# A change to a kernel

A Trainium2 kernel in raw Bass. Each change is traced through the code before it is run; then its result is given, and at the end why.

## The kernel

This version passes the check below. Parts that the changes do not touch are left out, as marked.

~~~python
import concourse.bass as bass
from concourse import mybir
from contextlib import ExitStack
def early_fusion_kernel(nc: bass.Bass, patches, txt, convT, conv_bias, cls, pos, inT, dw_w, dw_b, xpT, dtT, dt_b,
                        a_logs, d_skip, outT, router_w, router_b, w1, w2, w3, out):
    f32, bf16, u32, i32 = mybir.dt.float32, mybir.dt.bfloat16, mybir.dt.uint32, mybir.dt.int32
    ALU, ACT, AX = mybir.AluOpType, mybir.ActivationFunctionType, mybir.AxisListType
    B = patches.shape[0]
    KC = patches.shape[2]
    NPOS = patches.shape[3]
    NTXT = txt.shape[1]
    D = txt.shape[2]
    DH = D // 2
    L = NPOS + NTXT
    J = outT.shape[1]
    NS = a_logs.shape[2]
    RANK = (dtT.shape[0] - 64) if dtT.shape[0] > 64 else dtT.shape[0]
    E = router_w.shape[2]
    HID = w1.shape[3]
# ... lines 20 to 22 left out
    ROWS = [(NPOS + 1) // 2, NPOS // 2, NTXT]
    OFF = [0, ROWS[0], NPOS]
    R0 = ROWS[0]
    NT = (T + 127) // 128
    NX = (NT * 128 - E) // 128 + E
# ... lines 28 to 33 left out
    with top:
        def sem(name):
            return top.enter_context(nc.semaphore(name))
        def sb(stack, name, shape, dt=f32):
            return stack.enter_context(nc.sbuf_tensor(name, shape, dt))
        def ps(stack, name, shape):
            return stack.enter_context(nc.psum_tensor(name, shape, f32))
        ident = sb(top, "ident", [128, 128])
# ... lines 42 to 48 left out
        xn = [sb(s1, f"xn{p}", [R0, 3, D]) for p in range(2)]
# ... lines 50 to 54 left out
        emb_ps = ps(ps1, "emb_ps", [128, 2, 2, 512])
        tr_ps = ps(ps1, "tr_ps", [128, 2, 2, 512])
        s1.close()
# ... lines 58 to 63 stand in the diff
        xpT_s = sb(s2, "xpT_s", [128, J, xpT.shape[2]])
        dtT_s = sb(s2, "dtT_s", [dtT.shape[0], J * 128])
        outT_s = sb(s2, "outT_s", [128, J, D])
        dww = sb(s2, "dww", [128, J, 3])
        dwb = sb(s2, "dwb", [128, J])
        dtb = sb(s2, "dtb", [128, 2 * J])
        alog = sb(s2, "alog", [128, 2 * J, NS])
        a_neg = sb(s2, "a_neg", [128, 2 * J, NS])
        dsk = sb(s2, "dsk", [128, 2 * J])
        dsum = sb(s2, "dsum", [128, J])
        diag_d = sb(s2, "diag_d", [128, J, 128])
# ... lines 75 to 80 stand in the diff
        dt_in = sb(s2, "dt_in", [dtT.shape[0], L])
        bcf = sb(s2, "bcf", [96, 2, L])
        rest1 = sb(s2, "rest1", [96, L])
        mid = sb(s2, "mid", [96, L], bf16)
        bcs = [sb(s2, f"bcs{p}", [96, 2, L], bf16) for p in range(2)]
        absx = sb(s2, "absx", [128, J, L])
        relx = sb(s2, "relx", [128, J, L])
        delta = sb(s2, "delta", [128, 2, J, L])
        du = [sb(s2, f"du{p}", [128, 2, J, L]) for p in range(2)]
# ... lines 90 to 95 stand in the diff
        y_ps = ps(ps2, "y_ps", [128, J, 512])
        misc = ps(ps2, "misc", [128, 512])
        s2.close()
# ... lines 99 to 102 left out
        w3_s = sb(s3, "w3_s", [128, HC, E, D])
# ... lines 104 to 166 left out
        set2 = sem("set2")
        pads = sem("pads")
        hx_in = [sem(f"hx_in{p}") for p in range(2)]
# ... lines 170 to 177 stand in the diff
        bcf_ok = sem("bcf_ok")
        split = sem("split")
# ... lines 180 to 190 stand in the diff
        zero_ok = sem("zero_ok")
        zero_out = sem("zero_out")
        H1_PARTS = [(0, NT // 4), (NT // 4, NT // 2), (NT // 2, NT)]
# ... lines 194 to 224 left out
        W2_DMAS = 9
        W3_DMAS = 3
        ROUTE_LT = NB + 3
# ... lines 228 to 251 stand in the diff
            return isinstance(i, int) and i == 0
        def is_last(i):
            return isinstance(i, int) and i == B - 1
        def front_uses():
            return [(n, kind, j, k) for n, (_, _, kind, j, k) in enumerate(USES) if kind != "o"]
        def t_of(t, n):
            return not isinstance(t, int) or 0 <= t < n
# ... lines 259 to 268 left out
        def expert_schedule(eng, step):
            for t in range(4):
                step(t, t % 2, t // 2)
            last = NX // 2 - 1
# ... lines 273 to 278 left out
        def _(sp):
# ... lines 280 to 286 left out
            sp.dma_start(posb[0:ROWS[1], 1, :], pos[R0:NPOS]).then_inc(w1_in, 16)
            sp.dma_start(emb_bias[1:R0, 0, :], conv_bias[0:R0 - 1]).then_inc(w1_in, 16)
            sp.dma_start(emb_bias[0:1, 0, :], cls).then_inc(w1_in, 16)
            sp.dma_start(emb_bias[0:ROWS[1], 1, :], conv_bias[0:ROWS[1]]).then_inc(w1_in, 16)
# ... lines 291 to 317 left out
            sp.dma_start(sorted_x.rearrange("(t p) d -> p t d", p=128),
                         zero_s[:, :].unsqueeze(1).to_broadcast([128, NX, D])).then_inc(zero_out, 16)
# ... lines 320 to 323 left out
            def load_res(i, p):
                sp.dma_start(hres[p][:, :, :].rearrange("r t d -> r (t d)"), h0_d[i]).then_inc(hres_in[p], 16)
            def store_h1(i, p, count):
                sp.wait_ge(misc_free, count)
                for t in range(3):
                    sp.dma_start(h1_d[bass.ds(L * i + OFF[t], ROWS[t])], hres[p][0:ROWS[t], t, :])\
                      .then_inc(h1_out[p], 16)
# ... lines 331 to 343 stand in the diff
            body(2, 0, 1)
            if B > 4:
                with sp.Fori(1, B // 2 - 1) as g:
# ... lines 347 to 356 stand in the diff
                sp.dma_start(d, src).then_inc(wr_in, 16)
            h1_v = h1_d.rearrange("(t p) d -> p t d", p=128)
            for n, (a, b) in enumerate(H1_PARTS):
                sp.dma_start(xn2[:, a:b, :], h1_v[:, a:b, :]).then_inc(h1_in[n], 16)
            for dst, src in ((w1_s, w1), (w2_s, w2), (w3_s, w3)):
                d = dst[tuple(slice(None) for _ in dst.shape)]
# ... lines 363 to 389 left out
        def _(gp):
            gp.memset(zero_s[:, :], 0.0).then_inc(zero_ok, 1)
            gp.memset(ident[:, :], 0.0).then_inc(gp_set, 1)
# ... lines 393 to 400 left out
            gp.memset(sel[:, :, :], 0.0).then_inc(gp_set, 1)
            for part in range(3):
                gp.wait_ge(gp_set, 3 + part)
                gp.affine_select(out=sel[:, :, :], in_=sel[:, :, :], compare_op=ALU.not_equal, fill=1.0,
                                 base=-32 * part, pattern=[[-1, 2 * NS], [0, 128]], channel_multiplier=1)\
                  .then_inc(gp_set, 1)
# ... lines 407 to 414 stand in the diff
                gp.tensor_tensor(hi, bcf[32:64, k, :], hi, ALU.subtract).then_inc(split, 1)
                gp.wait_ge(split, base + 2)
                gp.tensor_tensor(lo, rest1[64:96, :], mid[64:96, :], ALU.subtract).then_inc(split, 1)
                gp.wait_ge(split, base + 4)
            def delta_du(i, k, p):
                gp.wait_ge(sp_ln, 2 * i + k + 1)
                if not is_first(i):
                    gp.wait_ge(da_ok, 3 * (4 * (i - 1) + 2 * k + 2))
                gp.tensor_tensor(delta[:, k, :, :], relx[:, :, :], absx[:, :, :], ALU.add).then_inc(delta_ok, 1)
# ... lines 424 to 442 stand in the diff
            gp.affine_select(out=tri[:, :], in_=ones[:, :], compare_op=ALU.is_gt, fill=0.0, base=0,
                             pattern=[[1, 128]], channel_multiplier=-1).then_inc(gp_set, 1)
            gp.iota(start_f[:, :], pattern=[[128, NX]], base=0, channel_multiplier=0,
                    allow_small_or_imprecise_dtypes=True).then_inc(gp_set, 1)
            gp.iota(prio[:, :], pattern=[[-1, E]], base=E, channel_multiplier=0,
# ... lines 448 to 462 left out
        def _(act):
            def ln1(i, p, g):
# ... lines 465 to 469 left out
                act.activation(hnT[p][:, :, :], tr_ps[0:DH, p, :, 0:L], ACT.Copy).then_inc(hnT_ok, 1)
# ... lines 471 to 478 left out
            def take(i, n, kind, j, k, p):
                count = use_count(i, n)
                nxt = 0 if i is None else i + 1
                act.wait_ge(misc_full, count + 1)
                if kind == "x":
# ... lines 484 to 490 stand in the diff
                    act.activation(z_s[p][:, j, :], misc[:, 0:L], ACT.Copy).then_inc(misc_free, 1)
                elif kind == "dt":
                    act.activation(dt_in[:, :], misc[0:dtT.shape[0], 0:L], ACT.Copy).then_inc(misc_free, 1)
                elif kind == "bc":
                    if i is not None:
# ... lines 496 to 502 stand in the diff
                    if j == 0 and not (i is None and k == 0):
                        act.wait_ge(delta_ok, 2 * nxt + k)
                    b = dtb[:, J * k + j:J * k + j + 1]
                    act.activation(absx[:, j, :], misc[:, 0:L], ACT.Abs, bias=b).then_inc(sp_exp, 1)
                    act.activation(relx[:, j, :], misc[:, 0:L], ACT.Relu, bias=b).then_inc(misc_free, 1)
                    if j == 2:
                        c = 4 * (2 * nxt + k)
                        act.wait_ge(sp_exp, c + 3)
                        act.activation(absx[:, :, :], absx[:, :, :], ACT.Exp, scale=-1.0).then_inc(sp_exp, 1)
                        act.wait_ge(sp_exp, c + 4)
# ... lines 513 to 519 stand in the diff
                act.activation(u_s[:, :, :], xc[:, :, :], ACT.Silu).then_inc(u_ok, 1)
                act.preload_act_table_set("natural_log_exp_and_others")
            def exps(i, unit, items):
                k, half = unit // 2, unit % 2
                v = unit % 2
                V = 4 * i + unit
                for m in items:
                    j, n = m // HN, m % HN
                    if n == 0:
                        act.wait_ge(delta_ok, 2 * i + k + 1)
                        if not (isinstance(V, int) and V < 2):
                            act.wait_ge(scan_ok, 3 * (V - 2) + j + 1)
                    a = a_neg[:, J * k + j, half * HN + n:half * HN + n + 1]
# ... lines 533 to 555 stand in the diff
            if B > 2:
                with act.Fori(0, B // 2 - 1) as g:
# ... lines 558 to 563 stand in the diff
                act.wait_ge(tr2_ok, t + 1)
                if not (isinstance(t, int) and t < 2):
                    act.wait_ge(lg_ok, t - 1)
                act.activation(x2T[p][:, :, :], tr3[0:DH, p, 0:256].rearrange("p (a b) -> p a b", a=2),
                               ACT.Copy).then_inc(x2T_ok, 1)
# ... lines 569 to 571 left out
            def xsT_copy(t, p):
# ... lines 573 to 575 left out
                act.activation(xsT[p][:, :, :], tr3[0:DH, p, 0:256].rearrange("p (a b) -> p a b", a=2),
                               ACT.Copy).then_inc(xsT_ok, 1)
# ... lines 578 to 595 left out
        def _(pe):
            def embed(i, p, g):
# ... lines 598 to 600 left out
                for t in range(2):
                    for c in range(KC):
                        mm = pe.matmul(emb_ps[0:ROWS[t], p, t, 0:D], xt[p][:, c, OFF[t]:OFF[t] + ROWS[t]],
                                       convT_s[:, c, :], start=(c == 0), stop=(c == KC - 1))
                mm.then_inc(emb_mm, 1)
            def transpose1(i, p):
# ... lines 607 to 609 left out
                for t in range(3):
                    for h in range(2):
                        mm = pe.transpose(tr_ps[0:DH, p, h, OFF[t]:OFF[t] + ROWS[t]],
                                          xn[p][0:ROWS[t], t, DH * h:DH * h + DH], ident[0:ROWS[t], 0:ROWS[t]])
                mm.then_inc(tr_ok, 1)
# ... lines 615 to 625 left out
            with pe.Fori(1, B // 2 - 1) as g:
                embed_pair(2 * g, g)
            transpose1(B - 1, 1)
            def put(i, n, kind, j, k, p, g):
                count = use_count(i, n)
                nxt = 0 if i is None else i + 1
# ... lines 632 to 638 stand in the diff
                        mm = pe.matmul(misc[:, 0:L], inT_s[:, h, c0:c0 + 128], hx[p][:, h, :],
                                       start=(h == 0), stop=(h == 1))
                elif kind == "dt" or kind == "bc":
                    if kind == "dt":
                        pe.wait_ge(u_ok, nxt + 1)
                        c0, m = 192, dtT.shape[0]
                    else:
                        c0, m = 96 * k, 96
                    for jj in range(J):
                        mm = pe.matmul(misc[0:m, 0:L], xpT_s[:, jj, c0:c0 + m], u_s[:, jj, :],
                                       start=(jj == 0), stop=(jj == J - 1))
                elif kind == "p":
# ... lines 651 to 725 stand in the diff
                    pe.wait_ge(xn2_ok, t + 1)
                    if not (isinstance(t, int) and t < 2):
                        pe.wait_ge(x2T_ok, t - 1)
                    for h in range(2):
                        mm = pe.transpose(tr3[0:DH, p, 128 * h:128 * h + 128],
                                          xn2[:, bass.ds(t, 1), DH * h:DH * h + DH].rearrange("p o d -> p (o d)"),
                                          ident[:, :])
                    mm.then_inc(tr2_ok, 1)
                if t_of(t - 1, NT):
                    pe.wait_ge(x2T_ok, t)
                    b, c = (t - 1) // TB, (t - 1) % TB
                    for h in range(2):
                        mm = pe.matmul(lg_ps[:, b, E * c:E * c + E], x2T[1 - p][:, h, :], rw_s[:, h, :],
                                       start=(h == 0), stop=(h == 1), skip_group_check=True)
                    mm.then_inc(lg_ok, 1)
# ... lines 741 to 745 left out
            for ops, out_ps in ((tri, [lg_ps[:, n, :] for n in range(2)]), (ones, [b[:, :] for b in cnt_ps])):
                for n in range(NB):
                    a, b = 512 * n, min(512 * n + 512, NT * E)
                    mm = pe.matmul(out_ps[n][:, 0:b - a], ops[:, :], oh[:, a:b], start=True, stop=True)
            mm.then_inc(rank_ok, 1)
# ... lines 751 to 753 left out
            def transpose_x(t, p, g):
# ... lines 755 to 757 left out
                for h in range(2):
                    mm = pe.transpose(tr3[0:DH, p, 128 * h:128 * h + 128], xs[p][:, DH * h:DH * h + DH], ident[:, :])
                mm.then_inc(xsT_ps, 1)
            def expert(t, p, g):
                if t_in(t):
# ... lines 763 to 766 left out
                    for n, w in enumerate((w1_s, w2_s)):
                        for h in range(2):
                            mm = pe.matmul(up_ps[:, p, n, :], xsT[p][:, h, :],
                                           w[:, h, bass.ds(e, 1), :].rearrange("p o h -> p (o h)"),
                                           start=(h == 0), stop=(h == 1))
                    mm.then_inc(up_ok, 1)
                if t_in(t + 2):
                    transpose_x(t + 2, p, g + 1)
                if t_in(t - 1):
# ... lines 776 to 778 left out
                    for c in range(HC):
                        mm = pe.transpose(at_ps[:, 128 * c:128 * c + 128], act_s[1 - p][:, 128 * c:128 * c + 128],
                                          ident[:, :])
                    mm.then_inc(actT_ps, 1)
                if t_in(t - 2):
# ... lines 784 to 787 left out
                    for c in range(HC):
                        mm = pe.matmul(dn_ps[:, 0:D], actT[p][:, c, :],
                                       w3_s[:, c, bass.ds(e, 1), :].rearrange("p o h -> p (o h)"),
                                       start=(c == 0), stop=(c == HC - 1))
                    mm.then_inc(dn_ok, 1)
# ... lines 793 to 797 left out
        def _(dve):
# ... lines 799 to 806 left out
            def embed(i, p, g):
# ... lines 808 to 821 left out
                dve.tensor_tensor(total, me, mo, ALU.add).then_inc(st_chain, 1)
                dve.tensor_tensor(diff, me, mo, ALU.subtract).then_inc(st_chain, 1)
                dve.tensor_tensor(sq, se, so, ALU.add).then_inc(st_chain, 1)
                dve.wait_ge(st_chain, 11 * i + 6)
                dve.tensor_scalar(mean, total, 0.5, None, ALU.mult).then_inc(st_chain, 1)
                dve.tensor_tensor(diff, diff, diff, ALU.mult).then_inc(st_chain, 1)
                dve.tensor_scalar(var, sq, 1.0 / D, EPS, ALU.mult, ALU.add).then_inc(st_chain, 1)
                dve.wait_ge(st_chain, 11 * i + 9)
                dve.scalar_tensor_tensor(var, diff, 0.25, var, ALU.mult, ALU.add).then_inc(st_chain, 1)
# ... lines 831 to 847 left out
            dve.tensor_scalar(a_neg[:, :, :], a_neg[:, :, :], -1.0, None, ALU.mult).then_inc(set2, 1)
            dve.tensor_tensor(dsum[:, :], dsk[:, 0:J], dsk[:, J:2 * J], ALU.add).then_inc(set2, 1)
            dve.wait_ge(set2, 3)
            dve.wait_ge(gp_set, 2)
# ... lines 852 to 933 stand in the diff
                    dve.bn_stats(bst2[:, bass.ds(t, 1), :].rearrange("p o s -> p (o s)"),
                                 xn2[:, bass.ds(t, 1), :].rearrange("p o d -> p (o d)")).then_inc(ln2, 1)
# ... lines 936 to 956 left out
            done = [0]
            def step(ins):
                ins.then_inc(route, 1)
                done[0] += 1
                dve.wait_ge(route, done[0])
# ... lines 962 to 1007 left out
            def expert(t, p, g):
                if t_in(t):
# ... lines 1010 to 1012 left out
                    dve.tensor_tensor(act_s[p][:, :], g1[p][:, :], up_ps[:, p, 1, :], ALU.mult).then_inc(act_ok, 1)
                if t_in(t - 2):
# ... lines 1015 to 1017 left out
                    dve.tensor_copy(ys[p][:, :], dn_ps[:, 0:D]).then_inc(ys_ok, 1)
# ... lines 1019 to 1021 left out
            with dve.Fori(0, NT) as t:
                x = xn2[:, bass.ds(t, 1), :].rearrange("p o d -> p (o d)")
                dve.scalar_tensor_tensor(x, yr[:, bass.ds(t, 1), :].rearrange("p o d -> p (o d)"),
                                         prob[:, bass.ds(t, 1)], x, ALU.mult, ALU.add).then_inc(fin_ok, 1)
_INS = ["patches", "txt", "convT", "conv_bias", "cls", "pos", "inT", "dw_w", "dw_b", "xpT", "dtT", "dt_b", "a_logs",
        "d_skip", "outT", "router_w", "router_b", "w1", "w2", "w3"]
def kernel(x, txt, L0_tok_conv_w, L0_tok_conv_b, L0_tok_cls_token, L0_tok_pos_emb, L0_attn_in_proj_w, L0_attn_conv_w,
# ... lines 1029 to 1033 left out
    B, C, H, W = x.shape
    D, _, P, _ = L0_tok_conv_w.shape
    n = H // P
    DH, J = D // 2, L0_attn_out_proj_w.shape[1] // 128
    R = L0_attn_dt_proj_w.shape[2]
    S = L0_attn_A_logs.shape[1]
    E, _, HID = L0_ffn_w1.shape
# ... lines 1041 to 1079 left out
    L = n * n + 1 + txt.shape[1]
# ... lines 1081 to 1084 left out
~~~

## The check

Each version is built for the chip and then run in the instruction-level simulator with its race detector on. The run must end, and the outputs must be finite and agree with the reference within bounds. A version can fail by a data race, a semaphore race, a deadlock, NaN or inf, wrong values, a read of memory that it has not written, or a refusal by the build. The simulator fills memory that was never written with NaN and refuses most reads of bytes that still belong to an earlier tile.

## Change 1, to the kernel above

~~~diff
--- before.py
+++ after.py
@@ -58,6 +58,8 @@
         ps1.close()
         HN = NS // 2
         PAIRS = HN // 2
+        DP = PAIRS - 1
+        ND = J * DP
         RING = 6
         s2 = ExitStack()
         inT_s = sb(s2, "inT_s", [DH, 2, 2 * J * 128])
@@ -75,6 +77,7 @@
         sel = sb(s2, "sel", [96, 2 * NS, 128], bf16)
         hx = [sb(s2, f"hx{p}", [DH, 2, L]) for p in range(2)]
         hres = [sb(s2, f"hres{p}", [R0, 3, D]) for p in range(2)]
+        xraw = sb(s2, "xraw", [128, J, L])
         xc = sb(s2, "xc", [128, J, L])
         u_s = sb(s2, "u_s", [128, J, L])
         z_s = [sb(s2, f"z_s{p}", [128, J, L]) for p in range(2)]
@@ -90,6 +93,9 @@
         dA = [sb(s2, f"dA{v}", [128, J, HN, L + 1]) for v in range(2)]
         h_s = sb(s2, "h_s", [128, J, HN, L + 1])
         hc = sb(s2, "hc", [128, RING, 2, L])
+        gb = sb(s2, "gb", [128, 2, L])
+        gc = sb(s2, "gc", [128, 2, L])
+        hcg = sb(s2, "hcg", [128, J, 2, L])
         yg = sb(s2, "yg", [128, J, L])
         ps2 = ExitStack()
         bc_ps = ps(ps2, "bc_ps", [128, 2, 2, 512])
@@ -170,8 +176,8 @@
         hres_in = [sem(f"hres_in{p}") for p in range(2)]
         misc_full = sem("misc_full")
         misc_free = sem("misc_free")
-        xc_mid = sem("xc_mid")
         xc_left = sem("xc_left")
+        xc_ok = sem("xc_ok")
         u_ok = sem("u_ok")
         sp_exp = sem("sp_exp")
         sp_ln = sem("sp_ln")
@@ -180,11 +186,16 @@
         delta_ok = sem("delta_ok")
         du_ok = sem("du_ok")
         bc_full = sem("bc_full")
+        g_full = sem("g_full")
+        g_ready = sem("g_ready")
         dbu = sem("dbu")
+        dbu_g = sem("dbu_g")
         da_ok = sem("da_ok")
         scan_ok = sem("scan_ok")
         hc_full = sem("hc_full")
         hc_free = sem("hc_free")
+        hcg_full = sem("hcg_full")
+        hcg_free = sem("hcg_free")
         skip_ok = sem("skip_ok")
         gated = sem("gated")
         h1_out = [sem(f"h1_out{p}") for p in range(2)]
@@ -228,24 +239,32 @@
         ROUTE_HOT = NB + 5
         ROUTE_ALL = ROUTE_HOT + 2 + 2 * NB + 1 + E + 3 + 2 + 5 + E + 1
         block = top.enter_context(nc.Block())
-        USES = [(0, 3, "o", 0, 0), (0, 3, "o", 1, 0), (0, 3, "o", 2, 0),
-                (1, 2, "z", 0, 0), (1, 3, "z", 1, 0), (1, 3, "z", 2, 0),
-                (1, 3, "x", 0, 0), (1, 3, "x", 1, 0), (1, 3, "x", 2, 0),
-                (2, 2, "dt", 0, 0), (2, 3, "bc", 0, 0), (2, 3, "bc", 0, 1),
-                (2, 3, "p", 0, 0), (2, 3, "p", 1, 0), (2, 3, "p", 2, 0),
-                (3, 3, "p", 0, 1), (3, 3, "p", 1, 1), (3, 3, "p", 2, 1)]
-        SUMS = [(5, 3), (6, 2), (7, 2), (8, 2), (9, 2), (10, 1)]
+        USES = [(0, "d", "x", 0, 0), (0, "d", "x", 1, 0), (0, "d", "x", 2, 0),
+                (1, "a", "o", 0, 0), (1, "b", "o", 1, 0), (1, "c", "o", 2, 0), (1, "d", "z", 0, 0),
+                (2, "a", "dt", 0, 0), (2, "b", "bc", 0, 0), (2, "c", "bc", 0, 1),
+                (2, "d", "p", 0, 0), (2, "d", "p", 1, 0), (2, "d", "p", 2, 0),
+                (3, "a", "z", 1, 0), (3, "b", "z", 2, 0),
+                (3, "c", "p", 0, 1), (3, "d", "p", 1, 1), (3, "d", "p", 2, 1)]
+        O_LAST, BC0, Z_LAST = 5, 8, 14
+        SUMS = [("d", 0), ("g", 0), ("d", 1), ("d", 2), ("g", 1), ("d", 3), ("g", 2)]
+        SUMS += [("d", n) for n in range(4, ND)]
         NO = 3
         NF = len(USES) - NO
         def use_count(i, n):
+            o_before = sum(1 for u in USES[:n] if u[2] == "o")
+            if i is None:
+                return n - o_before
+            if is_first(i):
+                return NF + n - o_before
+            if is_last(i):
+                return NF + len(USES) * i - NO + o_before
             if isinstance(i, int) and i == B:
-                return use_count(B - 1, NO) + n
-            return n - NO if i is None else NF + len(USES) * i - NO + n
-        LAST_USES = use_count(B - 1, NO)
-        def uses_at(i, unit, step):
+                return NF + len(USES) * (B - 1) + n
+            return NF + len(USES) * i - NO + n
+        def uses_at(i, unit, place):
             found = []
             for n, (a, b, kind, j, k) in enumerate(USES):
-                if (a, b) == (unit, step) and not (is_first(i) if kind == "o" else is_last(i)):
+                if (a, b) == (unit, place) and not (is_first(i) if kind == "o" else is_last(i)):
                     found.append((n, kind, j, k))
             return found
         def is_first(i):
@@ -331,13 +350,14 @@
             def body(i, p, g):
                 if not is_last(i):
                     if not is_first(i):
-                        sp.wait_ge(misc_full, use_count(i - 1, 8) + 1)
+                        first = isinstance(i, int) and i == 1
+                        sp.wait_ge(misc_full, use_count(None if first else i - 2, Z_LAST) + 1)
                     load_hx(i + 1, 1 - p)
                 if not (isinstance(i, int) and i < 2):
                     sp.wait_ge(h1_out[p], 48 * g)
                 load_res(i, p)
                 if not is_first(i):
-                    store_h1(i - 1, 1 - p, use_count(i, NO))
+                    store_h1(i - 1, 1 - p, use_count(i, O_LAST) + 1)
             load_hx(0, 0)
             body(0, 0, 0)
             body(1, 1, 0)
@@ -347,10 +367,10 @@
                     body(2 * g + 1, 1, g)
                     body(2 * g + 2, 0, g + 1)
             body(B - 1, 1, B // 2 - 1)
-            store_h1(B - 1, 1, LAST_USES + NO)
+            store_h1(B - 1, 1, use_count(B, NO))
             for p in range(2):
                 sp.wait_ge(h1_out[p], 48 * (B // 2))
-            sp.wait_ge(misc_free, LAST_USES + NO)
+            sp.wait_ge(misc_free, use_count(B, NO))
             sp.wait_ge(zero_out, 32 if PADDED else 16)
             for dst, src in ((rw_s, router_w), (rb_s, router_b)):
                 d = dst[tuple(slice(None) for _ in dst.shape)]
@@ -407,8 +427,8 @@
             for buf in (dA[0], dA[1], h_s):
                 gp.memset(buf[:, :, :, 0:1], 0.0).then_inc(pads, 1)
             def split_bc(i, k, p):
-                base = 4 * (2 * i + k)
-                gp.wait_ge(misc_free, use_count(None if is_first(i) else i - 1, 10 + k) + 1)
+                base = 4 * (2 * (0 if i is None else i + 1) + k)
+                gp.wait_ge(misc_free, use_count(i, BC0 + k) + 1)
                 hi, lo = bcs[p][32:64, k, :], bcs[p][64:96, k, :]
                 gp.tensor_tensor(rest1[64:96, :], bcf[64:96, k, :], lo, ALU.subtract).then_inc(split, 1)
                 gp.tensor_tensor(mid[64:96, :], bcf[64:96, k, :], lo, ALU.subtract).then_inc(split, 1)
@@ -424,19 +444,51 @@
                 gp.wait_ge(delta_ok, 2 * i + k + 1)
                 gp.wait_ge(u_ok, i + 1)
                 if not (isinstance(i, int) and i < 2):
-                    gp.wait_ge(dbu, 3 * PAIRS * 4 * (i - 1))
+                    gp.wait_ge(dbu, ND * 4 * (i - 1))
+                    gp.wait_ge(dbu_g, J * 4 * (i - 1))
                 gp.tensor_tensor(du[p][:, k, :, :], delta[:, k, :, :], u_s[:, :, :], ALU.mult).then_inc(du_ok, 1)
+            def times_b(i, unit, p):
+                k, U = unit // 2, 4 * i + unit
+                gp.wait_ge(g_ready, 2 * U + 1)
+                gp.wait_ge(du_ok, 2 * i + k + 1)
+                for j in range(J):
+                    if not (isinstance(U, int) and U == 0):
+                        gp.wait_ge(hcg_full, J * (U - 1) + j + 1)
+                    gp.tensor_tensor(h_s[:, j, 0:2, 1:L + 1], gb[:, :, :],
+                                     du[p][:, k, j:j + 1, :].to_broadcast([128, 2, L]), ALU.mult).then_inc(dbu_g, 1)
+            def times_c(i, unit):
+                U = 4 * i + unit
+                gp.wait_ge(g_ready, 2 * U + 2)
+                for j in range(J):
+                    gp.wait_ge(scan_ok, J * U + j + 1)
+                    if not (isinstance(U, int) and U == 0):
+                        gp.wait_ge(hcg_free, J * (U - 1) + j + 1)
+                    gp.tensor_tensor(hcg[:, j, :, :], h_s[:, j, 0:2, 1:L + 1], gc[:, :, :], ALU.mult)\
+                      .then_inc(hcg_full, 1)
             def body(i, p):
-                for k in range(2):
-                    split_bc(i, k, p)
-                for k in range(2):
-                    delta_du(i, k, p)
+                for unit in range(4):
+                    if unit == 3 and not is_last(i):
+                        delta_du(i + 1, 0, 1 - p)
+                    times_c(i, unit)
+                    if unit < 3:
+                        times_b(i, unit + 1, p)
+                    elif not is_last(i):
+                        times_b(i + 1, 0, 1 - p)
+                        delta_du(i + 1, 1, 1 - p)
+                    if unit == 2 and not is_last(i):
+                        for k in range(2):
+                            split_bc(i, k, 1 - p)
+            for k in range(2):
+                split_bc(None, k, 0)
+            delta_du(0, 0, 0)
+            times_b(0, 0, 0)
+            delta_du(0, 1, 0)
             body(0, 0)
-            body(1, 1)
             if B > 2:
-                with gp.Fori(1, B // 2) as g:
-                    body(2 * g, 0)
+                with gp.Fori(0, B // 2 - 1) as g:
                     body(2 * g + 1, 1)
+                    body(2 * g + 2, 0)
+            body(B - 1, 1)
             gp.wait_ge(h1_in[0], 16)
             gp.memset(ones[:, :], 1.0).then_inc(gp_set, 1)
             gp.wait_ge(gp_set, 7)
@@ -484,7 +536,10 @@
                     if i is not None:
                         act.wait_ge(u_ok, nxt)
                     act.activation(xc[:, j, :], misc[:, 0:L], ACT.Identity, bias=dwb[:, j:j + 1],
-                                   scale=dww[:, j, 1:2]).then_inc(xc_mid, 1)
+                                   scale=dww[:, j, 1:2])
+                    act.activation(xraw[:, j, :], misc[:, 0:L], ACT.Copy).then_inc(misc_free, 1)
+                elif kind == "o":
+                    act.activation(hres[p][0:ROWS[j], j, :], misc[0:ROWS[j], 0:D], ACT.Copy).then_inc(misc_free, 1)
                 elif kind == "z":
                     if j == 0 and i is not None and not is_first(i):
                         act.wait_ge(gated, 3 * i)
@@ -496,7 +551,8 @@
                         act.wait_ge(split, 4 * (2 * (nxt - 1) + k + 1))
                     act.activation(bcf[:, k, :], misc[0:96, 0:L], ACT.Copy).then_inc(bcf_ok, 1)
                     if i is not None and not is_first(i):
-                        act.wait_ge(bc_full, 8 * 4 * (nxt - 1))
+                        act.wait_ge(bc_full, 2 * DP * 4 * (nxt - 1))
+                        act.wait_ge(g_full, 2 * 4 * (nxt - 1))
                     act.wait_ge(bcf_ok, 2 * nxt + k + 1)
                     act.activation(bcs[p][:, k, :], misc[0:96, 0:L], ACT.Copy).then_inc(misc_free, 1)
                 elif kind == "p":
@@ -513,7 +569,7 @@
                         act.wait_ge(misc_free, count + 1)
                         act.activation(absx[:, :, :], absx[:, :, :], ACT.Ln, bias=1.0).then_inc(sp_ln, 1)
             def silu(nxt, i):
-                act.wait_ge(misc_free, use_count(i, 8) + 1)
+                act.wait_ge(xc_ok, J * nxt + J)
                 if i is not None:
                     act.wait_ge(skip_ok, nxt)
                     act.wait_ge(du_ok, 2 * nxt)
@@ -533,23 +589,41 @@
                     e = act.activation(dA[v][:, j, n, 1:L + 1], delta[:, k, j, :], ACT.Exp, scale=a)
                     if n == HN - 1:
                         e.then_inc(da_ok, 1)
+            def copy_b(U):
+                act.wait_ge(g_full, 2 * U + 1)
+                if not (isinstance(U, int) and U == 0):
+                    act.wait_ge(dbu_g, J * U)
+                act.activation(gb[:, :, :], bc_ps[:, 1, :, 0:L], ACT.Copy).then_inc(g_ready, 1)
+            def copy_c(U):
+                act.wait_ge(g_full, 2 * U + 2)
+                if not (isinstance(U, int) and U == 0):
+                    act.wait_ge(hcg_full, J * U)
+                act.activation(gc[:, :, :], bc_ps[:, 1, :, 0:L], ACT.Copy).then_inc(g_ready, 1)
             def body(i, p):
                 for unit in range(4):
-                    for step in range(8):
-                        if (unit, step) == (2, 0) and not is_last(i):
+                    after, at = (i, unit + 1) if unit < 3 else (i + 1, 0)
+                    none = unit == 3 and is_last(i)
+                    items = [] if none else list(range(J * HN))
+                    def some(n):
+                        exps(after, at, items[:n])
+                        del items[:n]
+                    for place in "abcd":
+                        for n, kind, j, k in uses_at(i, unit, place):
+                            take(i, n, kind, j, k, 1 - p)
+                            if unit < 3:
+                                some(2)
+                        if place == "a":
+                            copy_c(4 * i + unit)
+                        if place == "b" and not none:
+                            copy_b(4 * i + unit + 1)
+                        if place == "c" and unit == 1 and not is_last(i):
                             silu(i + 1, i)
-                        items = range(3 * step, 3 * step + 3)
-                        if unit < 3:
-                            exps(i, unit + 1, items)
-                        elif not is_last(i):
-                            exps(i + 1, 0, items)
-                        for n, kind, j, k in uses_at(i, unit, step):
-                            if kind != "o":
-                                take(i, n, kind, j, k, 1 - p)
+                    some(J * HN)
             for n, kind, j, k in front_uses():
                 if kind == "dt":
                     silu(0, None)
                 take(None, n, kind, j, k, 0)
+            copy_b(0)
             act.wait_ge(pads, 3)
             exps(0, 0, range(J * HN))
             body(0, 0)
@@ -558,6 +632,8 @@
                     body(2 * g + 1, 1)
                     body(2 * g + 2, 0)
             body(B - 1, 1)
+            for t in range(NO):
+                take(B, t, "o", t, 0, 1)
             act.wait_ge(ln2, LN2_VAR)
             act.activation(root[:, :], stat[:, 4, :], ACT.Sqrt).then_inc(sqrt2, 1)
             def x2T_copy(t, p):
@@ -632,7 +708,7 @@
                 if not (isinstance(count, int) and count == 0):
                     pe.wait_ge(misc_free, count)
                 if kind == "x" or kind == "z":
-                    if kind == "z" and j == 0:
+                    if kind == "x" and j == 0:
                         pe.wait_ge(hx_in[p], 16 * g + 16)
                     c0 = 128 * j + (J * 128 if kind == "z" else 0)
                     for h in range(2):
@@ -651,75 +727,110 @@
                     r = slice(64 * k, 64 * k + RANK)
                     mm = pe.matmul(misc[:, 0:L], dtT_s[r, 128 * j:128 * j + 128], dt_in[r, :], start=True, stop=True)
                 elif kind == "o":
-                    pe.wait_ge(gated, 3 * i)
+                    if j == 0:
+                        pe.wait_ge(gated, 3 * i)
+                        pe.wait_ge(hres_in[p], 16 * g + 16)
                     for jj in range(J):
                         mm = pe.matmul(misc[0:ROWS[j], 0:D], yg[:, jj, OFF[j]:OFF[j] + ROWS[j]], outT_s[:, jj, :],
-                                       start=(jj == 0), stop=(jj == J - 1))
+                                       start=(jj == 0), stop=False)
+                    mm = pe.matmul(misc[0:ROWS[j], 0:D], ident[0:ROWS[j], 0:ROWS[j]], hres[p][0:ROWS[j], j, :],
+                                   start=False, stop=True)
                 mm.then_inc(misc_full, 1)
-            def broadcast(i, unit, step, p):
+            def broadcast(slot, p, unit, c, pair, done):
+                k, half = unit // 2, unit % 2
+                for m in range(2):
+                    n = c * NS + half * HN + 2 * pair + m
+                    mm = pe.matmul(bc_ps[:, slot, m, 0:L], sel[:, n, :], bcs[p][:, k, :], start=True, stop=True)
+                mm.then_inc(done, 1)
+            def add(i, unit, n):
+                who, r = SUMS[n]
                 U = 4 * i + unit
-                k, half = unit // 2, unit % 2
-                if unit % 2 == 0 and step == 0:
-                    pe.wait_ge(split, 4 * (2 * i + k + 1))
-                if step >= 6:
-                    pe.wait_ge(hc_full, 12 * U + 3 * (step - 6) + 3)
-                elif step >= 2:
-                    pe.wait_ge(dbu, 12 * U + 3 * (step - 2) + 3)
-                elif not (isinstance(U, int) and U == 0):
-                    pe.wait_ge(hc_full, 12 * (U - 1) + 3 * (step + 2) + 3)
+                if who == "d":
+                    pe.wait_ge(hc_full, ND * U + r + 1)
+                else:
+                    pe.wait_ge(hcg_full, J * U + r + 1)
                 for m in range(2):
-                    n = (0 if step < 4 else NS) + half * HN + 2 * (step % 4) + m
-                    mm = pe.matmul(bc_ps[:, step % 2, m, 0:L], sel[:, n, :], bcs[p][:, k, :], start=True, stop=True)
-                mm.then_inc(bc_full, 1)
-            def accumulate(i, unit, n):
-                for m in range(2):
-                    if m == 0:
-                        pe.wait_ge(hc_full, 12 * (4 * i + unit) + n + 1)
-                    mm = pe.matmul(y_ps[:, n % 3, 0:L], ident[:, :], hc[:, n % RING, m, :],
-                                   start=False, stop=unit == 3 and n >= 3 * (PAIRS - 1) and m == 1)
-                mm.then_inc(hc_free, 1)
-            def sums_at(i, unit, step):
-                first = 0
-                for at, count in SUMS:
-                    for n in range(first, first + count):
-                        if at == step:
-                            accumulate(i, unit, n)
-                        elif at == step + 8 and unit > 0:
-                            accumulate(i, unit - 1, n)
-                        elif at == step + 8 and not is_first(i):
-                            accumulate(i - 1, 3, n)
-                    first += count
+                    x = hc[:, (ND * unit + r) % RING, m, :] if who == "d" else hcg[:, r, m, :]
+                    mm = pe.matmul(y_ps[:, r % J, 0:L], ident[:, :], x, start=False,
+                                   stop=unit == 3 and who == "d" and r >= ND - J and m == 1)
+                mm.then_inc(hc_free if who == "d" else hcg_free, 1)
+            def add_before(i, unit, first, last):
+                if not (is_first(i) and unit == 0):
+                    for n in range(first, last):
+                        add(i if unit else i - 1, (unit - 1) % 4, n)
             def skip(i):
                 if not is_first(i):
                     pe.wait_ge(gated, 3 * i)
                 for j in range(J):
                     mm = pe.matmul(y_ps[:, j, 0:L], diag_d[:, j, :], u_s[:, j, :], start=True, stop=False)
                 mm.then_inc(skip_ok, 1)
+            def puts(i, unit, place, p, g):
+                for n, kind, j, k in uses_at(i, unit, place):
+                    put(i, n, kind, j, k, 1 - p, g + p - 1 if kind == "o" else g + p)
+                    if (unit, kind, j) == (0, "x", 1):
+                        skip(i)
             def body(i, p, g):
                 for unit in range(4):
-                    for step in range(8):
-                        broadcast(i, unit, step, p)
-                        if unit == 0 and step == 4:
-                            skip(i)
-                        sums_at(i, unit, step)
-                        for n, kind, j, k in uses_at(i, unit, step):
-                            put(i, n, kind, j, k, 1 - p, g + p)
+                    U = 4 * i + unit
+                    first = is_first(i) and unit == 0
+                    if not first:
+                        pe.wait_ge(hc_full, ND * (U - 1) + 2 * J)
+                    if unit % 2 == 0:
+                        pe.wait_ge(split, 4 * (2 * i + unit // 2 + 1))
+                    broadcast(0, p, unit, 0, 1, bc_full)
+                    add_before(i, unit, 4, 6)
+                    if not first:
+                        pe.wait_ge(hc_full, ND * U)
+                    else:
+                        pe.wait_ge(g_ready, 1)
+                    broadcast(1, p, unit, 0, 2, bc_full)
+                    add_before(i, unit, 6, 8)
+                    pe.wait_ge(dbu, ND * U + J)
+                    broadcast(0, p, unit, 0, 3, bc_full)
+                    puts(i, unit, "a", p, g)
+                    add_before(i, unit, 8, 9)
+                    pe.wait_ge(dbu, ND * U + 2 * J)
+                    broadcast(1, p, unit, 1, 0, g_full)
+                    puts(i, unit, "b", p, g)
+                    add_before(i, unit, 9, 10)
+                    pe.wait_ge(g_ready, 2 * U + 2)
+                    if unit < 3:
+                        broadcast(1, p, unit + 1, 0, 0, g_full)
+                    elif not is_last(i):
+                        pe.wait_ge(split, 4 * (2 * (i + 1) + 1))
+                        broadcast(1, 1 - p, 0, 0, 0, g_full)
+                    puts(i, unit, "c", p, g)
+                    add_before(i, unit, 10, 12)
+                    if not (unit == 3 and is_last(i)):
+                        pe.wait_ge(g_ready, 2 * U + 3)
+                    broadcast(1, p, unit, 1, 1, bc_full)
+                    pe.wait_ge(dbu, ND * U + 3 * J)
+                    broadcast(0, p, unit, 1, 2, bc_full)
+                    if unit == 0 and is_last(i):
+                        skip(i)
+                    puts(i, unit, "d", p, g)
+                    for n in range(3):
+                        add(i, unit, n)
+                    pe.wait_ge(hc_full, ND * U + J)
+                    broadcast(1, p, unit, 1, 3, bc_full)
+                    add(i, unit, 3)
             pe.wait_ge(w2_in, 16 * W2_DMAS)
             pe.wait_ge(set2, 3 + J)
             pe.wait_ge(gp_set, 6)
             pe.wait_ge(hnT_ok, B)
             for n, kind, j, k in front_uses():
                 put(None, n, kind, j, k, 0, 0)
+            pe.wait_ge(split, 4)
+            broadcast(1, 0, 0, 0, 0, g_full)
             body(0, 0, 0)
             if B > 2:
                 with pe.Fori(0, B // 2 - 1) as g:
                     body(2 * g + 1, 1, g)
                     body(2 * g + 2, 0, g + 1)
             body(B - 1, 1, B // 2 - 1)
-            for step in range(3):
-                sums_at(B, 0, step)
+            add_before(B, 0, 4, 12)
             for t in range(NO):
-                put(B, t, "o", t, 0, 0, 0)
+                put(B, t, "o", t, 0, 1, B // 2 - 1)
             pe.wait_ge(wr_in, 32)
             def tile2(t, p):
                 if t_of(t, NT):
@@ -852,82 +963,69 @@
             for j in range(J):
                 dve.tensor_scalar(diag_d[:, j, :], ident[:, :], dsum[:, j:j + 1], None, ALU.mult).then_inc(set2, 1)
             dve.wait_ge(pads, 3)
-            def conv(i, n, j):
+            def conv(i):
                 nxt = 0 if i is None else i + 1
-                dve.wait_ge(xc_mid, 3 * nxt + j + 1)
-                dve.scalar_tensor_tensor(xc[:, j, 1:L], misc[:, 0:L - 1], dww[:, j, 0:1], xc[:, j, 1:L],
-                                         ALU.mult, ALU.add).then_inc(xc_left, 1)
-                dve.wait_ge(xc_left, 3 * nxt + j + 1)
-                dve.scalar_tensor_tensor(xc[:, j, 0:L - 1], misc[:, 1:L], dww[:, j, 2:3], xc[:, j, 0:L - 1],
-                                         ALU.mult, ALU.add).then_inc(misc_free, 1)
+                for j in range(J):
+                    dve.wait_ge(misc_free, use_count(i, j) + 1)
+                    dve.scalar_tensor_tensor(xc[:, j, 1:L], xraw[:, j, 0:L - 1], dww[:, j, 0:1], xc[:, j, 1:L],
+                                             ALU.mult, ALU.add).then_inc(xc_left, 1)
+                for j in range(J):
+                    dve.wait_ge(xc_left, J * nxt + j + 1)
+                    dve.scalar_tensor_tensor(xc[:, j, 0:L - 1], xraw[:, j, 1:L], dww[:, j, 2:3], xc[:, j, 0:L - 1],
+                                             ALU.mult, ALU.add).then_inc(xc_ok, 1)
             def gate(i, p):
-                dve.wait_ge(hc_free, 3 * PAIRS * 4 * (i + 1))
-                dve.wait_ge(misc_full, use_count(i, NO))
+                dve.wait_ge(hc_free, ND * 4 * (i + 1))
+                dve.wait_ge(hcg_free, J * 4 * (i + 1))
+                if not is_first(i):
+                    dve.wait_ge(misc_full, use_count(i, O_LAST) + 1)
                 for j in range(J):
                     dve.tensor_tensor(yg[:, j, :], y_ps[:, j, 0:L], z_s[p][:, j, :], ALU.mult).then_inc(gated, 1)
-            def residual(i, p, g, t, count):
-                dve.wait_ge(misc_full, count + 1)
-                if t == 0:
-                    dve.wait_ge(hres_in[p], 16 * g + 16)
-                dve.tensor_tensor(hres[p][0:ROWS[t], t, :], misc[0:ROWS[t], 0:D], hres[p][0:ROWS[t], t, :], ALU.add)\
-                   .then_inc(misc_free, 1)
-            between = [[(n, kind, jj, kk) for n, (a, _, kind, jj, kk) in enumerate(USES) if (a, jj) == divmod(m, J)]
-                       for m in range(4 * J)]
-            def body(i, p, g):
+            def body(i, p):
                 for unit in range(4):
                     k, U = unit // 2, 4 * i + unit
-                    hp = h_s[:, :, :, 1:L + 1]
-                    for step in range(8):
-                        if step != 4:
-                            dve.wait_ge(bc_full, 8 * U + step + 1)
-                        slot = bc_ps[:, step % 2, :, 0:L]
-                        q = step % 4
-                        if step == 0:
-                            if unit % 2 == 0:
-                                dve.wait_ge(du_ok, 2 * i + k + 1)
-                            dve.wait_ge(hc_full, 12 * U)
-                        if step == 4:
-                            for j in range(J):
-                                dve.wait_ge(dbu, 12 * U + 9 + j + 1)
-                                dve.wait_ge(da_ok, 3 * U + j + 1)
-                                a = dA[unit % 2][:, j, :, :].rearrange("p n t -> p (n t)")
-                                b = h_s[:, j, :, :].rearrange("p n t -> p (n t)")
-                                if k == 1:
-                                    a, b = a[:, ::-1], b[:, ::-1]
-                                dve.tensor_tensor_scan(b, a, b, 0.0, ALU.mult, ALU.add).then_inc(scan_ok, 1)
-                                for n, kind, jj, kk in between[unit * J + j]:
-                                    if kind == "x" and not is_last(i):
-                                        conv(i, n, jj)
-                                    elif kind == "o" and not is_first(i):
-                                        residual(i - 1, 1 - p, g + p - 1, jj, use_count(i, n))
-                            dve.wait_ge(bc_full, 8 * U + step + 1)
+                    if unit % 2 == 0:
+                        dve.wait_ge(du_ok, 2 * i + k + 1)
+                    if not (isinstance(U, int) and U == 0):
+                        dve.wait_ge(hc_full, ND * U)
+                    for q in range(1, DP + 1):
+                        dve.wait_ge(bc_full, 2 * DP * U + q)
                         for j in range(J):
-                            hq = hp[:, j, 2 * q:2 * q + 2, :]
-                            if step < 4:
-                                d2 = du[p][:, k, j:j + 1, :].to_broadcast([128, 2, L])
-                                dve.tensor_tensor(hq, slot, d2, ALU.mult).then_inc(dbu, 1)
-                            else:
-                                if q == 0:
-                                    dve.wait_ge(scan_ok, 3 * U + j + 1)
-                                n = 12 * U + 3 * q + j + 1 - RING
-                                if not (isinstance(n, int) and n <= 0):
-                                    dve.wait_ge(hc_free, n)
-                                dve.tensor_tensor(hc[:, (3 * q + j) % RING, :, :], hq, slot, ALU.mult)\
-                                   .then_inc(hc_full, 1)
-                        if unit == 0 and step == 3 and not is_first(i):
+                            dve.tensor_tensor(h_s[:, j, 2 * q:2 * q + 2, 1:L + 1], bc_ps[:, (q + 1) % 2, :, 0:L],
+                                              du[p][:, k, j:j + 1, :].to_broadcast([128, 2, L]), ALU.mult)\
+                               .then_inc(dbu, 1)
+                        if unit == 1 and q == 1 and not is_last(i):
+                            conv(i)
+                    for j in range(J):
+                        dve.wait_ge(dbu, ND * U + ND - J + j + 1)
+                        dve.wait_ge(dbu_g, J * U + j + 1)
+                        dve.wait_ge(da_ok, J * U + j + 1)
+                        a = dA[unit % 2][:, j, :, :].rearrange("p n t -> p (n t)")
+                        b = h_s[:, j, :, :].rearrange("p n t -> p (n t)")
+                        if k == 1:
+                            a, b = a[:, ::-1], b[:, ::-1]
+                        dve.tensor_tensor_scan(b, a, b, 0.0, ALU.mult, ALU.add).then_inc(scan_ok, 1)
+                        if unit == 0 and j == 0 and not is_first(i):
                             gate(i - 1, 1 - p)
-            for n, kind, j, k in front_uses():
-                if kind == "x":
-                    conv(None, n, j)
-            body(0, 0, 0)
+                    for q in range(1, DP + 1):
+                        dve.wait_ge(bc_full, 2 * DP * U + DP + q)
+                        for j in range(J):
+                            if q == 1:
+                                dve.wait_ge(scan_ok, J * U + j + 1)
+                            r = J * (q - 1) + j
+                            n = ND * U + r + 1 - RING
+                            if not (isinstance(n, int) and n <= 0):
+                                dve.wait_ge(hc_free, n)
+                            dve.tensor_tensor(hc[:, (ND * unit + r) % RING, :, :],
+                                              h_s[:, j, 2 * q:2 * q + 2, 1:L + 1], bc_ps[:, q % 2, :, 0:L], ALU.mult)\
+                               .then_inc(hc_full, 1)
+            conv(None)
+            body(0, 0)
             if B > 2:
                 with dve.Fori(0, B // 2 - 1) as g:
-                    body(2 * g + 1, 1, g)
-                    body(2 * g + 2, 0, g + 1)
-            body(B - 1, 1, B // 2 - 1)
+                    body(2 * g + 1, 1)
+                    body(2 * g + 2, 0)
+            body(B - 1, 1)
             gate(B - 1, 1)
-            for t in range(3):
-                residual(B - 1, 1, B // 2 - 1, t, LAST_USES + t)
             for n, (a, b) in enumerate(H1_PARTS):
                 dve.wait_ge(h1_in[n], 16)
                 with dve.Fori(a, b) as t:
~~~

### Trace

**Step 1. Hunks.**
- - `DP`, `ND`: old `12` and the eight steps of `range(3 * step, 3 * step + 3)` give J=3, HN=8, PAIRS=4, so DP=3, ND=9.
- New SBUF `xraw`, `gb`, `gc`, `hcg` (13·L floats per partition).
- Semaphores: `xc_mid` goes; `xc_ok`, `g_full`, `g_ready`, `dbu_g`, `hcg_full`, `hcg_free` come.
- `USES`, `SUMS`, `use_count` redone.
- SP: new `misc_full` and `misc_free` targets.
- GpSimd: `times_b`, `times_c` on state pair 0; `split_bc`, `delta_du` reordered.
- ScalarE: writes `xraw` and `hres`; `copy_b`, `copy_c` from `bc_ps[:, 1]`.
- PE: residual by `ident` matmul; new slot schedule; `add`.
- VectorE: `conv` from `xraw`; pairs 1 to 3 only; `residual` removed.

**Step 2. Use counts.** Front has 15 uses, body 0 has 15, middle bodies 18, the last 3. Body 1 starts at 15+18−3=30. The last starts at 18B−6, matching `NF + 18*i - NO`. The tail starts at 18B−3 = `NF + 18*(B-1)`. Index 5 is the last "o", 8 is bc0, 14 the last "z". `USES` is sorted by unit and place, so PE and ScalarE meet the uses in count order. `misc_free` is now raised by ScalarE alone.

**Step 3. SP.** `load_hx(i+1)` overwrites image i−1's buffer, last read by "z" 14 of body i−2 (front for i=1): the wait names exactly that. `hres_in`: i=2g+1 passes g for image 2g, i=2g+2 passes (g+1)−1 for image 2g+1; both give 16g+16. PE reads `hres`, ScalarE overwrites it after `misc_full`, the store waits for `misc_free` at `O_LAST`+1. The load wait that went with `residual` has reappeared on PE.

**Step 4. `bc_ps` slots.** Per unit U, PE writes, with the wait for the previous reader:
- B1 slot 0: `hc_full` 9(U−1)+6, readers of C2.
- B2 slot 1: `hc_full` 9U, readers of C3; `g_ready` 1 for U=0.
- B3 slot 0: `dbu` 9U+3.
- C0 slot 1: `dbu` 9U+6.
- next B0 slot 1: `g_ready` 2U+2.
- C1 slot 1: `g_ready` 2U+3, skipped only where no next B0 exists.
- C2 slot 0: `dbu` 9U+9.
- C3 slot 1: `hc_full` 9U+3.

VectorE reads `(q+1) % 2` = 0,1,0 and `q % 2` = 1,0,1, which agrees. `g_full` runs B0=1, C0=2, B0 of U=1 =3, matching `2U+1` and `2U+2`. A slot is two whole banks, so ScalarE on slot 1 and VectorE on slot 0 never share a bank. The Trainium skill, "Advanced Engine Details and Errata", says trn2 may read several PSUM banks in one instruction.

**Step 5. Early read of `bcs[p][:, 1]`.** In unit 1 PE broadcasts B0 of unit 2 (k=1), while its own `split` wait stands at 4(2i+1). Is the k=1 split ordered before it? GpSimd ends `split_bc` with `gp.wait_ge(split, base + 4)`, and later runs `times_c`. For i=0, PE's `add(0,0,1)` waits on `hcg_full` 1, raised after that wait. For i>0, the split falls in unit 2 of body i−1, and PE waits on `hcg_full` from `times_c(i-1, 3)`. The chain holds. Overwriting `bcs` waits for `bc_full` 24(nxt−1) and `g_full` 8(nxt−1); the latter equals 2U+2 for U=4(nxt−2)+3.

**Step 6. GpSimd operands.** All are SBUF: `gb`, `gc`, `du`, `h_s`, `hcg`.
- `gb`: written after `dbu_g` 3U, read after `g_ready` 2U+1.
- `gc`: written after `hcg_full` 3U, read after `g_ready` 2U+2.
- `h_s[:, j, 0:2]`: `times_b` waits `hcg_full` 3(U−1)+j+1, the scan waits `dbu_g`, `times_c` waits `scan_ok`.
- `hcg`: rewritten after `hcg_free` 3(U−1)+j+1; PE adds g0, g1, g2 in order.
- `du`: rewrite waits `dbu` 36(i−1) and `dbu_g` 12(i−1).
- `delta[:, k]`: rewrite follows `da_ok` and the `du_ok` waits in `times_b`.

Every new buffer has its writer ahead of its first reader.

**Step 7. Ring and `y_ps`.** Slot `(9*unit + r) % 6` stays continuous, since 36 is a multiple of 6. `SUMS` is d0,g0,d1,d2,g1,d3,g2,d4…d8, twelve entries, covered by 0–2, 3, and 4–11 in the next unit. VectorE r=0..5 needs `hc_free` up to 9U, given by `add_before(…,10,12)`. r=6,7,8 need d0,d1,d2, all added before the unit ends. Bank `r % J` equals j. `stop` falls on d6..d8 of unit 3, the last per bank. `gate` waits for `hc_free` 36(i+1) and `hcg_free` 12(i+1); `skip` waits for `gated` 3i and precedes `add(i,0,0)` in both the last and other bodies. `yg` is rewritten after the "o" matmuls through `misc_full`.

**Step 8. Cycles?**
- Front: `silu` needs `xc_ok` 3 from `conv(None)`, which needs `misc_free` 1..3. ScalarE's "p" k=1 needs `delta_ok` 1, raised before `times_b(0,0,0)` blocks on `copy_b(0)`.
- Unit 0: `gate(i-1)` needs PE past `add_before(10,12)`; that needs `dbu` 9U+6 and `copy_c`, which needs `times_c(U-1)`. None needs the scan of U.
- Unit 1: `silu` needs `conv(i)` after q=1, `skip_ok` and `du_ok` 2(i+1), all from earlier work.
- Unit 3: "p" at place c needs `delta_du(i+1,0)`, which needs `sp_ln` from unit 2 place d and follows `split_bc`. `delta_du(i+1,1)` needs place d, whose puts depend on `times_c(U-1)`, `times_b(U)`, `split_bc` and `delta_du(i+1,0)`, all ahead of it on GpSimd.
- `exps` for U+1 waits only for scans of U−1.

Each wait points backwards in the schedule.

**Step 9. The `xc` write without an increment.** `act.activation(xc[:, j, :], …)` now signals nothing; the next activation, into `xraw`, raises `misc_free`. VectorE's `conv` and PE's next write of `misc` both rest on that increment. The Trainium skill, "PSUM — Partial Sum Buffer", states that ScalarE's queue is strict FIFO and that an increment attached to an engine instruction fires at its completion. The `xraw` copy reads the same L columns behind the `xc` activation in that queue, so its increment covers both on that reading; completion order is not spelled out for ScalarE, which leaves some risk. The rewrite of `xc` and `xraw` waits for `u_ok` nxt, after `xc_ok`.

**Step 10. Values and space.** Rows `c*NS + half*HN + 2*pair + m` match the `h_s` pairs. The residual is a float32 identity matmul inside the "o" group, with `stop` moved to it. L is not printed, so the SBUF total cannot be formed; growth is 52·L bytes per partition.

**Step 11. Forecast.** No fault follows from the printed lines. The riskiest new access is `conv`'s read of `xc`, closed by `dve.wait_ge(misc_free, use_count(i, j) + 1)` on the `xraw` increment; next is the early `bcs` read, closed through `hcg_full`. SBUF space is the open remainder. The version should pass.

Verdict before the run: it passes the check (chance of passing: 72 in 100).

### Result

The version failed with a data race.

~~~text
RaceCondition: Serialization hazard (Pool instruction with Q7 core 4 reading SBUF partitions 64-79 then Pool instruction with Q7 core 0 reading SBUF partitions 64-79): the earlier instruction is Pool instruction #48 and engine Pool is only synchronized with Pool instructions through #45 when the current instruction issues; two Q7 cores both reading, or both writing, the same 16 SBUF partitions at the same time can corrupt data and hang the Pool engine (seen on trn2 hardware). Make the Pool engine wait for the earlier instruction's completion before it issues the current one.
Earlier instruction:
I-465 :  PL TensorTensor wait:S[hcg_full]>=9 out=[dt.float32@h_s_set+4401:[[6600, 128], [275, 2], [1, 274]]] in=[dt.float32@gb_set:[[548, 128], [1, 548]], dt.float32@du0_set+1370:[[1644, 128], [0, 2], [1, 274]]] op=AluOpType.mult  update:S[dbu_g]++1
Current instruction:
I-467 :  PL TensorTensor wait:S[misc_free]>=21 out=[dt.float32@rest1_set+17536:[[274, 32], [1, 274]]] in=[dt.float32@bcf_set+35072:[[548, 32], [1, 274]], dt.bfloat16@bcs1_set+35072:[[548, 32], [1, 274]]] op=AluOpType.subtract  update:S[split]++1
~~~

## Trying a fix

The earlier instruction I-465 is `times_b(0, 3, 0)` at j=2: its `hcg_full` wait is 3·2+2+1=9. Its operands span 128 partitions, so core 4 reads 64-79. The current I-467 opens `split_bc(0, 0, 1)`, whose wait is `use_count(0, 8)`+1=21. Its operands start at partition 64, so core 0 reads 64-79. The `hcg_full` waits synchronize Pool through the last `times_c`, #45, but nothing waits for the three `times_b` instructions, #46 to #48. The change set this off by placing `split_bc` directly behind `times_b` in unit 2. A repair can wait for `dbu_g` 3·(4i+4) before the first split. One wait before the k loop suffices, since each `split_bc` ends on `split` base+4. The front split already follows `pads` through `conv`, `silu` and `misc_free`.

~~~diff
--- before.py
+++ after.py
@@ -477,4 +477,5 @@
                         delta_du(i + 1, 1, 1 - p)
                     if unit == 2 and not is_last(i):
+                        gp.wait_ge(dbu_g, J * 4 * (i + 1))
                         for k in range(2):
                             split_bc(i, k, 1 - p)
~~~

For i=0 the wait asks for 12, exactly what `times_b` of units 0 to 3 has raised; every later body adds 12. The increments come from instructions already issued, whose own waits do not depend on `split_bc`, so no cycle is added. Both directions between the 128-partition and 32-partition Pool work are then closed. The remaining risk is a second fault hidden later, such as a semaphore race in a middle body, wrong values or the unsignalled `xc` write. Chance of passing: 77 in 100.

The patched version passed the check.

The run confirms that the check finds no hazard once the added wait stands; the patched version was not run on a chip. The patch cures the fault: `gp.wait_ge(dbu_g, J * 4 * (i + 1))` holds the split until the multiplies of `times_b(i, 3, p)` have completed. It gives up the overlap of those multiplies with the start of `split_bc`, and no other part of the change.

## Why change 1 failed

The rule comes from the message: two Q7 cores must not both read, or both write, the same 16 partitions at once. It goes by partitions, so it binds instructions that share no tensor.

The split's `misc_free` wait orders nothing here: ScalarE takes that use at place "b" before `copy_b(4 * i + unit + 1)`, which `times_b` itself needs.

In the kernel before the change, `split_bc` followed the `du` multiply of the body before, and its `misc_free` target came after `silu`'s `act.wait_ge(du_ok, 2 * nxt)`. That wait covered the multiply's completion.

The Trainium skill, "GPSIMD Engine Reference", says consecutive Pool instructions are no barrier between cores. On trn2, as the message says, such a meeting has been seen and can corrupt data and hang the engine; whether the cores meet depends on timing.

The trace in hindsight. Step 6 checked GpSimd buffer by buffer and closed with "Every new buffer has its writer ahead of its first reader." No step looked at which Pool instruction now stands directly before `split_bc`. Step 5 quoted its closing `gp.wait_ge(split, base + 4)` but not its entry. The trace treated Pool instructions on disjoint tensors as needing no order. So step 11's "No fault follows from the printed lines" and its forecast of a pass are false.

The printed `body` shows both calls and the `unit == 2` condition, so the adjacency could be read from the code. Spotting the hazard also needed the message's rule on shared partitions.

The counts in steps 2, 3 and 4 hold. Step 8's "`exps` for U+1 waits only for scans of U−1" is too strong, since `exps` also has `act.wait_ge(delta_ok, 2 * i + k + 1)`; that wait plays no part in this fault. Step 9's named risk, the `xc` write without an increment, also stands in the patched version; the pass in the simulator does not settle it for the chip.

To carry over. The Q7 cores are counted from an operand's start partition. When a change reorders GpSimd compute work, look for two instructions, in either order, that both read or both write the same 16 partitions through operands with different start partitions, such as a slice `64:96` and all 128 partitions. Check that a wait, direct or through another engine, covers the earlier instruction's completion, even if they share no tensor.
